# A change to a kernel

A Trainium2 kernel in raw Bass. Each change is traced through the code before it is run; then its result is given, and at the end why.

## The inputs

From the reference program:

~~~python
kernel_name = 'mk_adaln_d1_jaxref_r8_b1b5b4'
~~~

The reference program's inputs, by name, type and shape:

~~~text
L0_attn_x: float32 [4, 1024, 128]
L0_attn_ln_gamma: float32 [128]
L0_attn_ln_beta: float32 [128]
L0_attn_W_in: float32 [512, 128]
L0_attn_conv_w: float32 [256, 1, 4]
L0_attn_conv_b: float32 [256]
L0_attn_W_out: float32 [128, 256]
L0_attn_A: float32 [16, 16]
L0_attn_Bm: float32 [16, 256]
L0_attn_Cm: float32 [16, 256]
L0_ffn_router_w1: float32 [128, 128]
L0_ffn_router_w2: float32 [128, 16]
L0_ffn_w1: float32 [16, 128, 256]
L0_ffn_w2: float32 [16, 128, 256]
L0_ffn_w3: float32 [16, 256, 128]
L0_c: float32 [4, 128]
L0_wmod: float32 [128, 768]
~~~

## The kernel

This version passes the check below. Parts that the changes do not touch are left out, as marked.

~~~python
from contextlib import ExitStack
import concourse.bass as bass
from concourse import mybir
F32 = mybir.dt.float32
BF16 = mybir.dt.bfloat16
U32 = mybir.dt.uint32
I32 = mybir.dt.int32
ALU = mybir.AluOpType
ACT = mybir.ActivationFunctionType
P = 128
STEPS = 8
LN_EPS = 1e-5
CAPACITY = 32
CONV_TAPS = 4
LOWEST = -3.4028234e38
class Order:
    def __init__(self, eng, sem):
        self.eng, self.sem, self.at = eng, sem, 0
    def after(self, ins):
        self.at += 1
        ins.then_inc(self.sem, 1)
        self.eng.wait_ge(self.sem, self.at)
def adaln_block(nc, x, vectors, w_mod, w_in_t, w_in_x, w_out_t, a_pair, c_m, b_m_t, router_w1,
                router_w2, w1, w2, w3, out):
    B, L, D = x.shape
    CH = L // STEPS
    INNER = w_in_t.shape[1] // 2
    M = INNER // P
    S = a_pair.shape[0]
    E, _, DFF = w1.shape
    FH = DFF // P
    G = 4
    NG = E // G
    HALF = STEPS // 2
    W = HALF * CH
    UNITS = 2 * B
    SLOTS = 8
    PAD = (STEPS - 1) * S
    assert CH == P and D == P and M == 2 and STEPS * S == P and G * CAPACITY == P and W == 512
    assert B == 4 and CH == 2 * STEPS * STEPS and E <= 32
    x_rows = x.rearrange("b (c j) d -> b c (j d)", j=STEPS)
    out_rows = out.rearrange("b (c j) d -> b c (j d)", j=STEPS)
    norm_rows = nc.dram_tensor("norm_rows", [B * L, D], F32, kind="Internal").ap()
    norm_by_chunk = norm_rows.rearrange("(b c j) d -> b c (j d)", b=B, j=STEPS)
    with ExitStack() as ctx:
        def sb(name, shape, dt=F32):
            return ctx.enter_context(nc.sbuf_tensor(name, shape, dt))
        def sem(name):
            return ctx.enter_context(nc.semaphore(name))
        bank = [ctx.enter_context(nc.psum_tensor(f"bank{i}", [P, W], F32)) for i in range(8)]
        ident = sb("ident", [P, P])
# ... lines 52 to 66 left out
        r1 = sb("r1", [P, P])
        r2 = sb("r2", [P, 2, 2 * E])
# ... lines 69 to 97 left out
        gate_z = sb("gate_z", [P, M, B, STEPS * CH])
# ... lines 99 to 105 left out
        xhat3 = sb("xhat3", [P, 2, HALF, D])
        h2_t = sb("h2_t", [P, 2, W])
        routed = xs
# ... lines 109 to 136 left out
        slot_row = sb("slot_row", [P, NG * B], U32)
        def over(base, at, dt, *shape):
            n = 1
            for d in shape:
                n *= d
            flat = base[:, :, :, :].rearrange("p m b t -> p (m b t)")
            size = 2 if dt == BF16 else 4
            ap = flat[:, at // 4:(at + n * size) // 4]
            ap = ap if dt == F32 else ap.bitcast(dt)
            names = "abcdef"[:len(shape)]
            return ap.rearrange(f"p ({' '.join(names)}) -> p {' '.join(names)}",
                                **dict(zip(names[1:], shape[1:]))), at + n * size
        onehot, _ = over(conv, 0, BF16, NG, B, STEPS * CH)
        picked, at = over(gate_z, 0, F32, NG, B, D)
        picked_t, at = over(gate_z, at, F32, 2, G, B, CAPACITY)
        silu_g, at = over(gate_z, at, F32, 2, FH * P)
        hidden = xn_t[:, 1].rearrange("p (q f) t -> p q f t", q=G)
        value, at = over(gate_z, at, F32, B, D)
        rest, at = over(gate_z, at, F32, B, D)
        parts, at = over(gate_z, at, BF16, NG, 3, B, D)
# ... lines 157 to 159 left out
        in_c, in_r1, in_r2 = sem("in_c"), sem("in_r1"), sem("in_r2")
# ... lines 161 to 178 left out
        xz_mm, u_ready, xz_read = sem("xz_mm"), sem("u_ready"), sem("xz_read")
# ... lines 180 to 183 left out
        sc_mm, sc_read, y_ready = sem("sc_mm"), sem("sc_read"), sem("y_ready")
        out_mm, x1_ready = sem("out_mm"), sem("x1_ready")
        xhat3_ready, stored = sem("xhat3_ready"), [sem("stored0"), sem("stored1")]
        tr3_done, h2_ready, router_mm, routed_ready = (
            sem("tr3_done"), sem("h2_ready"), sem("router_mm"), sem("routed_ready"))
        logits_mm, logits_ready = sem("logits_mm"), sem("logits_ready")
# ... lines 190 to 192 left out
        slots_mm, slots_ready = sem("slots_mm"), sem("slots_ready")
        picked_in = [sem(f"picked_in{g}") for g in range(NG)]
        ptr_done, pickt_ready = sem("ptr_done"), sem("pickt_ready")
        ffn_mm, silu_g_ready, hidden_ready = sem("ffn_mm"), sem("silu_g_ready"), sem("hidden_ready")
        eout_mm, value_ready = sem("eout_mm"), sem("value_ready")
        hi_ready, mid_ready, lo_ready, rest_ready = (
            sem("hi_ready"), sem("mid_ready"), sem("lo_ready"), sem("rest_ready"))
        onehot_ready = sem("onehot_ready")
        scatter_mm, final_ready = sem("scatter_mm"), sem("final_ready")
# ... lines 202 to 204 left out
        y_bank, small_bank = bank[6], bank[7]
        sc_bank, out_bank, tr3_bank, router_bank = bank[2:4], bank[4], bank[0], bank[1]
        logit_bank, other_bank = bank[5], bank[6]
        ptr_bank, slot_bank, ffn_bank, eout_bank = bank[0], (bank[1], bank[7]), bank[2:4], bank[4]
        scatter_bank = [bank[5], bank[6], bank[7]]
        VAR1 = [1, 2] + [b + 2 for b in range(2, B)]
        VAR2 = [3] + [B + b + 1 for b in range(1, B)]
        H_READY = [[1, None]] + [[2 * b, 2 * b + 1] for b in range(1, B)]
        POW = (0, 6, 9)
        block = ctx.enter_context(nc.Block())
        @block.sync
        def _(sp):
# ... lines 217 to 226 left out
            sp.dma_start(wout_t[:, :, :], w_out_t).then_inc(in_wout, 16)
            sp.dma_start(r1[:, :], router_w1).then_inc(in_r1, 16)
            sp.wait_ge(const_ready, 4)
            for j in range(STEPS):
                sp.dma_start(c_block[S * j:S * (j + 1), j, :], c_m).then_inc(in_c, 16)
            sp.dma_start(r2[:, 0, 0:E], router_w2).then_inc(in_r2, 16)
            sp.dma_start(r2[:, 1, E:2 * E], router_w2).then_inc(in_r2, 16)
            def load_expert(e):
                s = e % SLOTS
                sp.dma_start(experts[:, s, 0:DFF], w1[e]).then_inc(in_expert[s], 16)
                sp.dma_start(experts[:, s, DFF:2 * DFF], w2[e]).then_inc(in_expert[s], 16)
                sp.dma_start(experts[:, s, 2 * DFF:].rearrange("p (f d) -> p f d", f=FH), w3[e]).then_inc(
                    in_expert[s], 16)
            for e in range(SLOTS):
                load_expert(e)
            for n in range(UNITS):
                b, hf = n // 2, n % 2
                sp.wait_ge(xhat3_ready, n + 1)
                sp.dma_start(norm_by_chunk[b][:, hf * W:(hf + 1) * W],
                             xhat3[:, hf].rearrange("p j d -> p (j d)")).then_inc(stored[hf], 16)
            for e in range(SLOTS, E):
                if e % G == 0:
# ... lines 249 to 264 left out
            def power(kind, b, j0, n, count):
                pool.wait_ge(var_ready, count)
                r = rstd[:, kind, b, j0:j0 + n]
                ins = pool.tensor_tensor(r, var[:, kind, b, j0:j0 + n], minus_half[:, 0:n], ALU.pow)
                if kind != 1:
                    order.after(ins)
                    ins = pool.tensor_tensor(neg_shift[:, kind, b, j0:j0 + n], neg_mean[:, kind, b, j0:j0 + n], r,
                                             ALU.mult)
                ins.then_inc(rstd_ready, 1)
# ... lines 274 to 286 left out
            def per_row(table, b, n):
                return table[:, b, 0:D].unsqueeze(1).to_broadcast([P, n, D])
            def modulated(b):
                pool.wait_ge(mod_ready, b + 1)
                for hf in range(1 if b == 0 else 2):
                    pool.wait_ge(xhat_ready, 2 * b + hf + 1)
                    tiles = slice(hf * HALF, (hf + 1) * HALF)
                    order.after(pool.tensor_tensor(hs[:, b, tiles], xhat[:, tiles, :], per_row(scale_a, b, HALF),
                                                   ALU.mult))
                    pool.tensor_tensor(hs[:, b, tiles], hs[:, b, tiles], per_row(shift_a, b, HALF), ALU.add
                                       ).then_inc(h_ready, 1)
            def base(b):
                pool.wait_ge(xn_ready, 2 * (b + 1))
                pool.wait_ge(gates_ready, 1)
                order.after(pool.tensor_tensor(hs[:, b], hs[:, b], per_row(gates, b, STEPS), ALU.mult))
                pool.tensor_tensor(hs[:, b], hs[:, b], xs[:, b], ALU.add).then_inc(base_ready, 1)
# ... lines 303 to 340 left out
        def _(act):
            def norm(kind, dst, src, b, j0, n, ready):
                act.wait_ge(rstd_ready, ready)
                for j in range(n):
                    ins = act.activation(dst(j), src(j), ACT.Identity, scale=rstd[:, kind, b, j0 + j:j0 + j + 1],
                                         bias=neg_shift[:, kind, b, j0 + j:j0 + j + 1])
                return ins
            def first_norm(b):
                for hf in range(2):
                    if b == 1 and hf == 1:
                        act.wait_ge(h0_ready, 1)
                    elif b > 0:
                        act.wait_ge(h_ready, H_READY[b - 1][hf])
                    norm(0, lambda j: xhat[:, hf * HALF + j, :], lambda j: xs[:, b, hf * HALF + j, :], b, hf * HALF,
                         HALF, VAR1[b]).then_inc(xhat_ready, 1)
            def silu_conv(b):
                act.wait_ge(conv_done, b + 1)
                act.activation(conv[:, 0, b], conv[:, 0, b], ACT.Silu).then_inc(silu_done, 1)
            def power_step(r, k):
                n = 1 << k
                act.wait_ge(pow_mm, POW[r] + k + 1)
                ins = act.activation(powers[:, r, (n + 1) * S:(2 * n + 1) * S], small_bank[0:S, 0:n * S], ACT.Copy)
                if n == 4 and r < 2:
                    act.activation(powers[:, r + 1, S:2 * S], small_bank[0:S, 3 * S:4 * S], ACT.Copy)
                    ins = act.activation(plain[:, r + 1, 0, :], small_bank[0:S, 4 * S:5 * S], ACT.Copy)
                elif n < 4:
                    ins = act.activation(plain[:, r, k + 1, :], small_bank[0:S, n * S:(n + 1) * S], ACT.Copy)
                ins.then_inc(pow_ready, 1)
# ... lines 369 to 394 left out
            for b in range(B):
# ... lines 396 to 420 left out
                for hf in range(2):
                    n += 1
                    act.wait_ge(xz_mm, n)
                    act.activation(conv[:, 1, b, hf * W:(hf + 1) * W], xz_bank[(n - 1) % 4][:, :], ACT.Silu,
                                   bias=conv_b[:, 1:2]).then_inc(xz_read, 1)
                for k in range(2 * M):
                    hf, m = k // M, k % M
                    n += 1
                    act.wait_ge(xz_mm, n)
                    act.activation(gate_z[:, m, b, hf * W:(hf + 1) * W], xz_bank[(n - 1) % 4][:, :],
                                   ACT.Tanh, scale=0.5).then_inc(xz_read, 1)
# ... lines 432 to 440 left out
            def third_norm(k):
                b, hf = k // 2, k % 2
                if k >= 2:
                    act.wait_ge(tr3_done, k - 1)
                    act.wait_ge(stored[hf], 16 * (k // 2))
                norm(2, lambda j: xhat3[:, hf, j, :], lambda j: hs[:, b, hf * HALF + j, :], b, hf * HALF, HALF,
                     2 * B + k + 1).then_inc(xhat3_ready, 1)
            def second_modulation(k):
                b, hf = k // 2, k % 2
                act.wait_ge(tr3_done, k + 1)
                if k >= 2:
                    act.wait_ge(router_mm, k - 1)
                act.activation(h2_t[:, hf, :], tr3_bank[:, :], ACT.Identity, scale=mod_b[:, 1, b:b + 1],
                               bias=mod_b[:, 0, b:b + 1]).then_inc(h2_ready, 1)
            def router_silu(k):
                b, hf = k // 2, k % 2
                act.wait_ge(router_mm, k + 1)
                act.wait_ge(base_ready, B)
                act.activation(routed[:, b, hf * HALF:(hf + 1) * HALF, :],
                               router_bank[:, :].rearrange("p (j c) -> p j c", c=CH), ACT.Silu
                               ).then_inc(routed_ready, 1)
            for n in range(1, UNITS + 3):
                if n >= 3:
                    router_silu(n - 3)
                if 2 <= n <= UNITS + 1:
                    second_modulation(n - 2)
                if n <= UNITS:
                    third_norm(n - 1)
            act.wait_ge(max_ready, 1)
# ... lines 470 to 474 left out
            def chosen_norm(g):
                act.wait_ge(ptr_done, g + 1)
                if g >= 2:
                    act.wait_ge(ffn_mm, G * (g - 1))
                for b in range(B):
                    ins = act.activation(picked_t[:, g % 2, :, b, :],
                                         ptr_bank[:, b * P:(b + 1) * P].rearrange("p (q c) -> p q c", q=G),
                                         ACT.Identity, scale=mod_b[:, 1, b:b + 1], bias=mod_b[:, 0, b:b + 1])
                ins.then_inc(pickt_ready, 1)
            def part(g, i):
                if i == 0:
                    act.wait_ge(value_ready, g + 1)
                    act.activation(parts[:, g, 0], value, ACT.Copy).then_inc(hi_ready, 1)
                elif i == 1:
                    act.wait_ge(rest_ready, 2 * g + 1)
                    act.activation(parts[:, g, 1], rest, ACT.Copy).then_inc(mid_ready, 1)
                else:
                    act.wait_ge(rest_ready, 2 * g + 2)
                    act.activation(parts[:, g, 2], rest, ACT.Copy).then_inc(lo_ready, 1)
            chosen_norm(0)
            for e in range(E):
                g, q = e // G, e % G
                act.wait_ge(ffn_mm, e + 1)
                if e >= 2:
                    act.wait_ge(hidden_ready, e - 1)
                act.activation(silu_g[:, e % 2, :], ffn_bank[e % 2][:, 0:FH * P], ACT.Silu
                               ).then_inc(silu_g_ready, 1)
                if g >= 1 and q >= 2:
                    part(g - 1, q - 2)
# ... lines 504 to 511 left out
        def _(pe):
            pe.wait_ge(in_wmod, 16)
            for b in range(B):
                pe.wait_ge(cond_rows_ready, b + 1)
                pe.matmul(xz_bank[b][:, 0:3 * D], cond_rows[:, b, :], wmod[:, 0:3 * D], start=True, stop=True)
                pe.matmul(xz_bank[b][:, 3 * D:4 * D], cond_rows[:, b, :], wmod[:, 5 * D:6 * D], start=True,
                          stop=True).then_inc(mod_mm, 1)
            pe.matmul(small_bank[:, 0:B], wmod[:, 3 * D:4 * D], cond_s[:, :], start=True, stop=True)
            pe.matmul(small_bank[:, B:2 * B], wmod[:, 4 * D:5 * D], cond_s[:, :], start=True, stop=True
                      ).then_inc(mod_mm, 1)
            def power_product(r, k):
                tb, n = powers[:, r, :], 1 << k
                pe.wait_ge(pow_ready, POW[r] + k + 1)
                pe.matmul(small_bank[0:S, 0:n * S], plain[:, r, k, :], tb[:, S:(n + 1) * S], start=True, stop=True)
                pe.matmul(small_bank[0:S, n * S:(n + 1) * S], tb[:, n * S:(n + 1) * S], plain[:, r, k, :],
                          start=True, stop=True).then_inc(pow_mm, 1)
            for k in range(3):
                power_product(0, k)
# ... lines 530 to 536 left out
            pe.wait_ge(pow_ready, 5)
            pe.matmul(small_bank[:, 0:P], bin_w[:, :], powers[:, 0, 0:P], start=True, stop=True).then_inc(pow_mm, 1)
            def tap_product(b, hf, s, dest):
                inputs = xn_t[:, b % 2]
                w = w_taps[:, CONV_TAPS - 1 - s, :]
                out_t = dest[:, :].rearrange("p (j c) -> p j c", c=CH)
                last = s == CONV_TAPS - 1
                first = hf * HALF
                if hf == 1 or s == 0:
                    return pe.matmul(out_t, w, inputs[:, first - s:first - s + HALF, :], start=(s == 0), stop=last)
                pe.matmul(out_t[:, s:, :], w, inputs[:, 0:HALF - s, :], start=False, stop=False)
                return pe.matmul(out_t[:, 0:s, 1:], w, inputs[:, STEPS - s:, 0:CH - 1], start=False, stop=last)
# ... lines 549 to 552 left out
            def scan_product(k):
                pe.wait_ge(scan_step, k + 1)
                if k == 0:
                    pe.wait_ge(pow_ready, 14)
                    pe.wait_ge(const_ready, 6)
                    for i in range(STEPS):
                        ins = pe.matmul(small_bank[:, 0:B * 16], last_pad[:, 0, PAD - S * i:PAD - S * i + P],
                                        y1v[:, :, :, i], start=(i == 0), stop=(i == STEPS - 1))
                elif k == 1:
                    for i in range(STEPS):
                        ins = pe.matmul(small_bank[:, 64:64 + 2 * B], last_pad[:, 1, PAD - S * i:PAD - S * i + P],
                                        y2v[:, :, :, i], start=(i == 0), stop=(i == STEPS - 1))
                elif k == 2:
                    ins = pe.matmul(small_bank[0:S, 72:72 + B], ident[:, PAD:P], y3[:, :, 0], start=True, stop=True)
                elif k == 3:
                    ins = pe.matmul(small_bank[:, 76:76 + B], powers[:, 2, S:], carry3[:, :], start=True, stop=True)
                elif k == 4:
                    for i in range(STEPS):
                        n = 2 if i < STEPS - 1 else 1
                        ins = pe.matmul(c2[:, :, i + 1:i + 1 + STEPS * (n - 1) + 1:STEPS],
                                        ident[:, S * i:S * (i + 1)], y3[:, :, 0:n], start=True, stop=True)
                elif k == 5:
                    ins = pe.matmul(small_bank[:, 192:192 + 16 * B], powers[:, 1, S:],
                                    carry2[:, :, :].rearrange("p b C -> p (b C)"), start=True, stop=True)
                elif k == 6:
                    for i in range(STEPS):
                        n = 16 if i < STEPS - 1 else 15
                        ins = pe.matmul(c1[:, :, i + 1:i + 1 + STEPS * (n - 1) + 1:STEPS],
                                        ident[:, S * i:S * (i + 1)], y2[:, :, 0:n], start=True, stop=True)
                else:
                    ins = pe.matmul(tr_bank[1][:, :], powers[:, 0, S:], carry1[:, :, :].rearrange("p b C -> p (b C)"),
                                    start=True, stop=True)
                ins.then_inc(scan_mm, 1)
            pe.wait_ge(in_win, 16)
            for b in range(B):
# ... lines 588 to 595 left out
                if b == 0:
                    pe.wait_ge(pow_ready, 6)
                    pe.wait_ge(diag_ready, 1)
                    pe.matmul(small_bank[:, :], win_x[:, 1, :], tap_diag, start=True, stop=True).then_inc(pow_mm, 1)
                n = 8 * b
                def take_bank(n):
                    if n >= 4:
                        pe.wait_ge(xz_read, n - 3)
                    elif n == 0:
                        pe.wait_ge(raw_ready, B)
                    return xz_bank[n % 4]
                for hf in range(2):
                    pe.wait_ge(xnt_ready, 2 * b + hf + 1)
                    pe.matmul(take_bank(n)[:, :], win_t[:, 0:P], xn_t[:, b % 2, hf * HALF:(hf + 1) * HALF, :],
                              start=True, stop=True).then_inc(xz_mm, 1)
                    n += 1
                if b == 0:
# ... lines 613 to 618 left out
                for hf in range(2):
                    dest = take_bank(n)
                    for s in range(CONV_TAPS):
                        ins = tap_product(b, hf, s, dest)
                    ins.then_inc(xz_mm, 1)
                    n += 1
                    if b == B - 1:
                        scan_product(hf)
                for k in range(2 * M):
                    hf, m = k // M, k % M
                    pe.matmul(take_bank(n)[:, :], win_t[:, INNER + m * P:INNER + (m + 1) * P],
                              xn_t[:, b % 2, hf * HALF:(hf + 1) * HALF, :], start=True, stop=True
                              ).then_inc(xz_mm, 1)
                    n += 1
                    if b in (1, 2) and k < 3:
                        power_product(b, k)
                    if b == B - 1:
                        scan_product(2 + k)
                if b == 2:
                    pe.wait_ge(pow_ready, 13)
                    pe.wait_ge(const_ready, 7)
                    for r in (1, 2):
                        ins = pe.matmul(small_bank[:, (r - 1) * P:r * P], select_last[:, :],
                                        powers[:, r, 0:P], start=True, stop=True)
                    ins.then_inc(pow_mm, 1)
            scan_product(6)
            scan_product(7)
            pe.wait_ge(in_c, 16 * STEPS)
            pe.wait_ge(xz_read, 8 * B)
            for n in range(UNITS + 3):
                if n < UNITS:
                    b, hf = n // 2, n % 2
                    if n == 0:
                        pe.wait_ge(state_ready, 1)
                    else:
                        pe.wait_ge(sc_read, 2 * n)
                    for m in range(M):
                        for k in range(HALF):
                            ins = pe.matmul(sc_bank[m][:, k * CH:(k + 1) * CH],
                                            c_block[:, hf * HALF + k, m * P:(m + 1) * P], y1[:, b, :],
                                            start=True, stop=True)
                        ins.then_inc(sc_mm, 1)
                if n >= 3:
                    k2 = n - 3
                    pe.wait_ge(h2_ready, k2 + 1)
                    pe.wait_ge(in_r1, 16)
                    if k2 >= 1:
                        pe.wait_ge(routed_ready, k2)
                    pe.matmul(router_bank[:, :], r1[:, :], h2_t[:, k2 % 2, :], start=True, stop=True
                              ).then_inc(router_mm, 1)
                if 1 <= n <= UNITS:
                    k1 = n - 1
                    b = k1 // 2
                    pe.wait_ge(y_ready, 2 * (k1 + 1))
# ... lines 673 to 677 left out
                            ins = pe.matmul(out_bank[:, k * D:(k + 1) * D], y[:, k1 % 2, m, k * P:(k + 1) * P],
                                            wout_g[:, b, m, :], start=(m == 0), stop=(m == M - 1))
                    ins.then_inc(out_mm, 1)
                if 2 <= n <= UNITS + 1:
                    k2 = n - 2
                    pe.wait_ge(xhat3_ready, k2 + 1)
                    if k2 >= 1:
                        pe.wait_ge(h2_ready, k2)
                    for k in range(HALF):
                        ins = pe.transpose(tr3_bank[:, k * P:(k + 1) * P], xhat3[:, k2 % 2, k, :], ident[:, :])
                    ins.then_inc(tr3_done, 1)
            pe.wait_ge(in_r2, 32)
            pe.wait_ge(routed_ready, UNITS)
            for h in range(2):
                for b in range(B):
                    ins = pe.matmul(logit_bank[32 * b:32 * b + 32, :], r2[:, h, :],
                                    routed[:, b, :, h * (CH // 2):(h + 1) * (CH // 2)], start=(h == 0), stop=(h == 1))
            ins.then_inc(logits_mm, 1)
            pe.wait_ge(const_ready, 14)
            pe.wait_ge(found_ready, 1)
            pe.matmul(other_bank[:, 0:2 * CAPACITY], next_half[:, :], found[:, :], start=True, stop=True
                      ).then_inc(other_mm, 1)
            pick = ident[:, :].rearrange("p (b r q) -> p q r b", b=B, q=G)
            for what, src in enumerate((best_token, w_top)):
# ... lines 702 to 706 left out
                if what == 0:
                    pe.wait_ge(exp_ready, 1)
                    pe.wait_ge(merged, 1)
                    pe.matmul(other_bank[:, 2 * CAPACITY:2 * CAPACITY + 1], next_half[:, :], half_sum[:, 0:1],
                              start=True, stop=True).then_inc(other_mm, 1)
            def pick_transposes(g):
                pe.wait_ge(picked_in[g], 16 * B)
                if g >= 1:
                    pe.wait_ge(pickt_ready, g)
                for b in range(B):
                    ins = pe.transpose(ptr_bank[:, b * P:(b + 1) * P], picked[:, g, b, :], ident[:, :])
                ins.then_inc(ptr_done, 1)
            def expert_out(g):
                pe.wait_ge(hidden_ready, G * (g + 1))
                if g >= 1:
                    pe.wait_ge(value_ready, g)
                for b in range(B):
                    for f in range(FH):
                        for q in range(G):
                            s = (g * G + q) % SLOTS
                            w3_s = experts[:, s, 2 * DFF + f * D:2 * DFF + (f + 1) * D]
                            ins = pe.matmul(eout_bank[32 * q:32 * q + 32, b * D:(b + 1) * D],
                                            hidden[:, q, f, b * CAPACITY:(b + 1) * CAPACITY], w3_s,
                                            start=(f == 0), stop=(f == FH - 1))
                ins.then_inc(eout_mm, 1)
            pick_transposes(0)
            for e in range(E):
                g, q, s = e // G, e % G, e % SLOTS
                pe.wait_ge(in_expert[s], 48 * (e // SLOTS + 1))
                pe.wait_ge(pickt_ready, g + 1)
                if e >= 2:
                    pe.wait_ge(hidden_ready, e - 1)
                for half in range(2):
                    for f in range(FH):
                        at = half * DFF + f * P
                        ins = pe.matmul(ffn_bank[e % 2][:, (half * FH + f) * P:(half * FH + f + 1) * P],
                                        experts[:, s, at:at + P], picked_t[:, g % 2, q], start=True,
                                        stop=True)
                ins.then_inc(ffn_mm, 1)
                if q == 0 and g >= 1:
                    expert_out(g - 1)
                if q == 1 and g + 1 < NG:
                    pick_transposes(g + 1)
            expert_out(NG - 1)
            def scatter(n, g):
                b, hf = n // 2, n % 2
                for k in range(HALF):
                    j = hf * HALF + k
                    for i in range(3):
                        ins = pe.matmul(scatter_bank[n % 3][:, k * D:(k + 1) * D],
                                        onehot[:, g, b, j * CH:(j + 1) * CH], parts[:, g, i, b, :],
                                        start=(g == 0 and k == 0 and i == 0),
                                        stop=(g == NG - 1 and k == HALF - 1 and i == 2))
                return ins
            AHEAD = 3
            pe.wait_ge(onehot_ready, NG * B)
            pe.wait_ge(lo_ready, NG - 1)
            for n in range(AHEAD):
                for g in range(NG - 1):
                    scatter(n, g)
            pe.wait_ge(lo_ready, NG)
            for n in range(AHEAD):
                scatter(n, NG - 1).then_inc(scatter_mm, 1)
            for n in range(AHEAD, UNITS):
                pe.wait_ge(final_ready, n - 2)
                for g in range(NG):
                    ins = scatter(n, g)
                ins.then_inc(scatter_mm, 1)
        @block.vector
        def _(dve):
            order = Order(dve, dve_order)
            dve.memset(ones[:, :], 1.0).then_inc(ones_ready, 1)
            def ln_stats(kind, src, stats, b, j0, n):
# ... lines 780 to 796 left out
                dve.scalar_tensor_tensor(out=var[:, kind, b, j0:j0 + n], in0=gap2, scalar=0.25, in1=m2,
                                         op0=ALU.mult, op1=ALU.add).then_inc(var_ready, 1)
            def second_norm(b):
                dve.wait_ge(rstd_ready, VAR2[b])
                if b > 0:
                    dve.wait_ge(tr_done, 2 * b)
                for j in range(STEPS):
                    ins = dve.tensor_scalar(xn[:, j, :], hs[:, b, j, :], neg_mean[:, 1, b, j:j + 1],
                                            rstd[:, 1, b, j:j + 1], ALU.add, ALU.mult)
                    if j % HALF == HALF - 1:
                        ins.then_inc(xn_ready, 1)
            def stats_a(b):
                dve.wait_ge(in_x[b], 16)
                ln_stats(0, lambda j: xs[:, b, j, :], st1, b, 0, STEPS)
            def conv_tap(b, s):
                if s == 1:
                    dve.wait_ge(xz_read, 8 * b + 2)
                else:
                    dve.wait_ge(tap_done, 2 * b + s - 1)
                acc = conv[:, 0, b].rearrange("p (j c) -> p j c", c=CH)
                w = conv_w[:, CONV_TAPS - 1 - s:CONV_TAPS - s]
                dve.scalar_tensor_tensor(out=acc[:, s:, :], in0=u[:, 0:STEPS - s, 1:], scalar=w,
                                         in1=acc[:, s:, :], op0=ALU.mult, op1=ALU.add)
                dve.scalar_tensor_tensor(out=acc[:, 0:s, :], in0=u[:, STEPS - s:, 0:CH], scalar=w,
                                         in1=acc[:, 0:s, :], op0=ALU.mult, op1=ALU.add
                                         ).then_inc(tap_done if s < CONV_TAPS - 1 else conv_done, 1)
# ... lines 823 to 842 left out
            for b in range(B):
# ... lines 844 to 852 left out
                if b == 0:
# ... lines 854 to 859 left out
                    dve.scalar_tensor_tensor(out=raw, in0=gate_sign, scalar=-1.0, in1=gate_size, op0=ALU.add,
                                             op1=ALU.mult).then_inc(gates_ready, 1)
                    dve.wait_ge(gates_ready, 1)
            dve.wait_ge(in_wout, 16)
# ... lines 864 to 868 left out
            def columns(t):
                return t[:, :, :].rearrange("p b C -> p (b C)")
            dve.wait_ge(scan_in, B)
            dve.tensor_copy(columns(y1), y_bank[:, :]).then_inc(scan_step, 1)
            conv_tap(B - 1, 1)
            dve.wait_ge(scan_mm, 1)
            dve.tensor_copy(columns(y2), small_bank[:, 0:16 * B]).then_inc(scan_step, 1)
            conv_tap(B - 1, 2)
            dve.wait_ge(scan_mm, 2)
            dve.tensor_copy(columns(y3), small_bank[:, 64:64 + 2 * B]).then_inc(scan_step, 1)
            conv_tap(B - 1, 3)
            dve.wait_ge(scan_mm, 3)
            dve.tensor_copy(carry3[:, :], small_bank[0:S, 72:72 + B]).then_inc(scan_step, 1)
            dve.wait_ge(scan_mm, 4)
            dve.tensor_tensor(y3[:, :, 1], y3[:, :, 1], small_bank[:, 76:76 + B], ALU.add).then_inc(scan_step, 1)
            dve.wait_ge(scan_mm, 5)
            dve.wait_ge(const_ready, 10)
            dve.tensor_copy(carry2[:, :, 1:], small_bank[0:S, 128:128 + 16 * B].rearrange(
                "p (b C) -> p b C", b=B)[:, :, 1:]).then_inc(scan_step, 1)
            dve.wait_ge(scan_mm, 6)
            dve.tensor_tensor(columns(y2), columns(y2), small_bank[:, 192:192 + 16 * B], ALU.add).then_inc(scan_step, 1)
            dve.wait_ge(scan_mm, 7)
            dve.tensor_copy(carry1[:, :, 1:], tr_bank[0][0:S, :].rearrange("p (b C) -> p b C", b=B)[:, :, 1:]
                            ).then_inc(scan_step, 1)
            dve.wait_ge(scan_mm, 8)
            dve.tensor_tensor(columns(y1), columns(y1), tr_bank[1][:, :], ALU.add).then_inc(state_ready, 1)
            dve.wait_ge(const_ready, 13)
            order.after(dve.tensor_scalar(lane[:, :], lane[:, :], E, None, ALU.bitwise_and))
            order.after(dve.tensor_scalar(half_start[:, :], lane[:, :], float(L // 2 // E), None, ALU.mult))
            for n in range(UNITS + 1):
                if n < UNITS:
# ... lines 900 to 905 left out
                    for m in range(M):
                        dve.wait_ge(sc_mm, 2 * n + m + 1)
                        dve.tensor_tensor(conv[:, m, b, cols], conv[:, m, b, cols], sc_bank[m][:, :],
                                          ALU.add).then_inc(sc_read, 1)
                        dve.wait_ge(sc_read, 2 * n + m + 1)
                        dve.scalar_tensor_tensor(out=y[:, n % 2, m, :], in0=gate_z[:, m, b, cols], scalar=1.0,
                                                 in1=conv[:, m, b, cols], op0=ALU.add, op1=ALU.mult
                                                 ).then_inc(y_ready, 1)
                if 1 <= n <= UNITS:
# ... lines 915 to 918 left out
                    rows = hs[:, b, hf * HALF:(hf + 1) * HALF, :].rearrange("p j d -> p (j d)")
                    dve.tensor_tensor(rows, rows, out_bank[:, :], ALU.add).then_inc(x1_ready, 1)
                    dve.wait_ge(x1_ready, k1 + 1)
                    ln_stats(2, lambda j: hs[:, b, hf * HALF + j, :], st1, b, hf * HALF, HALF)
# ... lines 923 to 944 left out
            order.after(dve.tensor_tensor(best_token[:, :], best_token[:, :], keep[:, :], ALU.mult))
            dve.tensor_tensor(best_token[:, :], best_token[:, :], other_token, ALU.add).then_inc(weights_ready, 1)
            dve.tensor_copy(half_max[:, 0:1], found[:, 0:1])
            order.after(dve.tensor_copy(half_max[:, 1:2], other_bank[:, 0:1]))
# ... lines 949 to 952 left out
            dve.tensor_tensor(slot_row[:, :], slot_bank[0][:, 0:NG * B], batch_row[:, :, :].rearrange("p g b -> p (g b)"),
                              ALU.add).then_inc(slots_ready, 1)
            dve.tensor_copy(slot_at[:, 0, :], slot_bank[0][:, 0:NG * B])
            dve.wait_ge(merged, 1)
            dve.tensor_scalar(neg_max[:, 1:2], neg_max[:, 1:2], -1.0, None, ALU.mult).then_inc(max_ready, 1)
            dve.wait_ge(other_mm, 2)
            order.after(dve.tensor_copy(half_sum[:, 1:2], other_bank[:, 2 * CAPACITY:2 * CAPACITY + 1]))
# ... lines 960 to 967 left out
            dve.wait_ge(slots_mm, 2)
            dve.tensor_copy(slot_at[:, 1, :], slot_bank[1][:, 0:NG * B]).then_inc(slots_ready, 1)
            dve.wait_ge(slots_ready, 2)
            def one_hot(t):
                dve.tensor_scalar(onehot[:, t // B, t % B, :], token_of[:, :, :].rearrange("p j c -> p (j c)"),
                                  slot_at[:, 0, t:t + 1], None, ALU.is_equal).then_inc(onehot_ready, 1)
            def expert_value(g):
                dve.wait_ge(eout_mm, g + 1)
                if g >= 1:
                    dve.wait_ge(lo_ready, g)
                for b in range(B):
                    ins = dve.scalar_tensor_tensor(out=value[:, b, :], in0=eout_bank[:, b * D:(b + 1) * D],
                                                   scalar=slot_at[:, 1, g * B + b:g * B + b + 1],
                                                   in1=gates[:, b, D:2 * D], op0=ALU.mult, op1=ALU.mult)
                ins.then_inc(value_ready, 1)
            for e in range(E):
                g, q = e // G, e % G
                one_hot(e)
                dve.wait_ge(silu_g_ready, e + 1)
                if e >= G and q == 0:
                    dve.wait_ge(eout_mm, g)
                dve.tensor_tensor(hidden[:, q].rearrange("p f t -> p (f t)"), silu_g[:, e % 2, :],
                                  ffn_bank[e % 2][:, FH * P:2 * FH * P], ALU.mult).then_inc(hidden_ready, 1)
                if g >= 1 and q == 1:
                    expert_value(g - 1)
            expert_value(NG - 1)
            for n in range(UNITS):
                b, hf = n // 2, n % 2
                dve.wait_ge(scatter_mm, n + 1)
                rows = hs[:, b, hf * HALF:(hf + 1) * HALF, :].rearrange("p j d -> p (j d)")
                dve.tensor_tensor(rows, rows, scatter_bank[n % 3][:, :], ALU.add).then_inc(final_ready, 1)
def kernel(**inputs):
    import numpy as np
    import concourse.bacc as bacc
    from concourse.bass_utils import run_bass_kernel_spmd
    a = {n: np.ascontiguousarray(v) for n, v in inputs.items()}
    t = np.ascontiguousarray
    d = a["L0_attn_x"].shape[-1]
    inner = a["L0_attn_conv_w"].shape[0]
    m = inner // d
    vectors = np.concatenate([
        a["L0_c"].T, a["L0_attn_ln_gamma"][:, None], a["L0_attn_ln_beta"][:, None],
        a["L0_attn_conv_b"].reshape(m, d).T,
        a["L0_attn_conv_w"].reshape(m, d, -1).transpose(1, 0, 2).reshape(d, -1)], axis=1)
    arrays = dict(
        x=a["L0_attn_x"], vectors=t(vectors), w_mod=a["L0_wmod"],
        w_in_t=t(a["L0_attn_W_in"].T),
        w_in_x=t(a["L0_attn_W_in"][:inner].reshape(m, d, d).transpose(1, 0, 2)),
        w_out_t=t(a["L0_attn_W_out"].T.reshape(m, d, d).transpose(1, 0, 2)),
        a_pair=t(np.stack([a["L0_attn_A"], a["L0_attn_A"].T], axis=1)),
        c_m=a["L0_attn_Cm"],
        b_m_t=t(a["L0_attn_Bm"].T.reshape(m, d, -1).transpose(1, 0, 2)),
        router_w1=a["L0_ffn_router_w1"], router_w2=a["L0_ffn_router_w2"],
        w1=a["L0_ffn_w1"], w2=a["L0_ffn_w2"],
        w3=t(a["L0_ffn_w3"].reshape(a["L0_ffn_w3"].shape[0], -1, d, d).transpose(0, 2, 1, 3)),
    )
    nc = bacc.Bacc("TRN2", target_bir_lowering=False, num_devices=1)
    args = {n: nc.dram_tensor(f"in_{n}", v.shape, mybir.dt.from_np(v.dtype), kind="ExternalInput").ap()
            for n, v in arrays.items()}
    out = nc.dram_tensor("out_0", arrays["x"].shape, F32, kind="ExternalOutput").ap()
    adaln_block(nc, out=out, **args)
    r = run_bass_kernel_spmd(nc, [{f"in_{n}": v for n, v in arrays.items()}], core_ids=[0])
    return r.results[0]["out_0"]
~~~

## The check

Each version is built for the chip and then run in the instruction-level simulator with its race detector on. The run must end, and the outputs must be finite and agree with the reference within bounds. A version can fail by a data race, a semaphore race, a deadlock, NaN or inf, wrong values, a read of memory that it has not written, or a refusal by the build. The simulator fills memory that was never written with NaN and refuses most reads of bytes that still belong to an earlier tile.

## Change 1, to the kernel above

~~~diff
--- before.py
+++ after.py
@@ -34,6 +34,7 @@
     HALF = STEPS // 2
     W = HALF * CH
     UNITS = 2 * B
+    FFN_BUFS = 3
     SLOTS = 8
     PAD = (STEPS - 1) * S
     assert CH == P and D == P and M == 2 and STEPS * S == P and G * CAPACITY == P and W == 512
@@ -149,7 +150,7 @@
         onehot, _ = over(conv, 0, BF16, NG, B, STEPS * CH)
         picked, at = over(gate_z, 0, F32, NG, B, D)
         picked_t, at = over(gate_z, at, F32, 2, G, B, CAPACITY)
-        silu_g, at = over(gate_z, at, F32, 2, FH * P)
+        silu_g, at = over(gate_z, at, F32, FFN_BUFS, FH * P)
         hidden = xn_t[:, 1].rearrange("p (q f) t -> p q f t", q=G)
         value, at = over(gate_z, at, F32, B, D)
         rest, at = over(gate_z, at, F32, B, D)
@@ -205,8 +206,8 @@
         y_bank, small_bank = bank[6], bank[7]
         sc_bank, out_bank, tr3_bank, router_bank = bank[2:4], bank[4], bank[0], bank[1]
         logit_bank, other_bank = bank[5], bank[6]
-        ptr_bank, slot_bank, ffn_bank, eout_bank = bank[0], (bank[1], bank[7]), bank[2:4], bank[4]
-        scatter_bank = [bank[5], bank[6], bank[7]]
+        ptr_bank, slot_bank, ffn_bank, eout_bank = bank[0], (bank[1], bank[7]), bank[1:4], bank[4]
+        scatter_bank = bank[5:8] + bank[1:4] + [bank[0], bank[4]]
         VAR1 = [1, 2] + [b + 2 for b in range(2, B)]
         VAR2 = [3] + [B + b + 1 for b in range(1, B)]
         H_READY = [[1, None]] + [[2 * b, 2 * b + 1] for b in range(1, B)]
@@ -459,11 +460,11 @@
                 act.activation(routed[:, b, hf * HALF:(hf + 1) * HALF, :],
                                router_bank[:, :].rearrange("p (j c) -> p j c", c=CH), ACT.Silu
                                ).then_inc(routed_ready, 1)
-            for n in range(1, UNITS + 3):
-                if n >= 3:
-                    router_silu(n - 3)
-                if 2 <= n <= UNITS + 1:
-                    second_modulation(n - 2)
+            for n in range(1, UNITS + 4):
+                if n >= 4:
+                    router_silu(n - 4)
+                if 3 <= n <= UNITS + 2:
+                    second_modulation(n - 3)
                 if n <= UNITS:
                     third_norm(n - 1)
             act.wait_ge(max_ready, 1)
@@ -495,9 +496,9 @@
             for e in range(E):
                 g, q = e // G, e % G
                 act.wait_ge(ffn_mm, e + 1)
-                if e >= 2:
-                    act.wait_ge(hidden_ready, e - 1)
-                act.activation(silu_g[:, e % 2, :], ffn_bank[e % 2][:, 0:FH * P], ACT.Silu
+                if e >= FFN_BUFS:
+                    act.wait_ge(hidden_ready, e - FFN_BUFS + 1)
+                act.activation(silu_g[:, e % FFN_BUFS, :], ffn_bank[e % FFN_BUFS][:, 0:FH * P], ACT.Silu
                                ).then_inc(silu_g_ready, 1)
                 if g >= 1 and q >= 2:
                     part(g - 1, q - 2)
@@ -620,10 +621,13 @@
                     dest = take_bank(n)
                     for s in range(CONV_TAPS):
                         ins = tap_product(b, hf, s, dest)
-                    ins.then_inc(xz_mm, 1)
+                        if b == B - 1 and hf * CONV_TAPS + s >= 2:
+                            if s == CONV_TAPS - 1:
+                                ins.then_inc(xz_mm, 1)
+                            scan_product(hf * CONV_TAPS + s - 2)
+                    if b < B - 1:
+                        ins.then_inc(xz_mm, 1)
                     n += 1
-                    if b == B - 1:
-                        scan_product(hf)
                 for k in range(2 * M):
                     hf, m = k // M, k % M
                     pe.matmul(take_bank(n)[:, :], win_t[:, INNER + m * P:INNER + (m + 1) * P],
@@ -632,8 +636,8 @@
                     n += 1
                     if b in (1, 2) and k < 3:
                         power_product(b, k)
-                    if b == B - 1:
-                        scan_product(2 + k)
+                    if b == B - 1 and k < 2:
+                        scan_product(6 + k)
                 if b == 2:
                     pe.wait_ge(pow_ready, 13)
                     pe.wait_ge(const_ready, 7)
@@ -641,31 +645,39 @@
                         ins = pe.matmul(small_bank[:, (r - 1) * P:r * P], select_last[:, :],
                                         powers[:, r, 0:P], start=True, stop=True)
                     ins.then_inc(pow_mm, 1)
-            scan_product(6)
-            scan_product(7)
             pe.wait_ge(in_c, 16 * STEPS)
             pe.wait_ge(xz_read, 8 * B)
-            for n in range(UNITS + 3):
+            def logits_of(b):
+                for h in range(2):
+                    ins = pe.matmul(logit_bank[32 * b:32 * b + 32, :], r2[:, h, :],
+                                    routed[:, b, :, h * (CH // 2):(h + 1) * (CH // 2)], start=(h == 0), stop=(h == 1))
+                return ins
+            for n in range(UNITS + 4):
                 if n < UNITS:
                     b, hf = n // 2, n % 2
                     if n == 0:
                         pe.wait_ge(state_ready, 1)
-                    else:
-                        pe.wait_ge(sc_read, 2 * n)
                     for m in range(M):
+                        if n > 0:
+                            pe.wait_ge(sc_read, 2 * n + m - 1)
                         for k in range(HALF):
                             ins = pe.matmul(sc_bank[m][:, k * CH:(k + 1) * CH],
                                             c_block[:, hf * HALF + k, m * P:(m + 1) * P], y1[:, b, :],
                                             start=True, stop=True)
                         ins.then_inc(sc_mm, 1)
-                if n >= 3:
-                    k2 = n - 3
-                    pe.wait_ge(h2_ready, k2 + 1)
+                if n >= 4:
+                    k4 = n - 4
+                    pe.wait_ge(h2_ready, k4 + 1)
                     pe.wait_ge(in_r1, 16)
-                    if k2 >= 1:
-                        pe.wait_ge(routed_ready, k2)
-                    pe.matmul(router_bank[:, :], r1[:, :], h2_t[:, k2 % 2, :], start=True, stop=True
+                    if k4 >= 1:
+                        pe.wait_ge(routed_ready, k4)
+                    pe.matmul(router_bank[:, :], r1[:, :], h2_t[:, k4 % 2, :], start=True, stop=True
                               ).then_inc(router_mm, 1)
+                if n == UNITS + 2:
+                    pe.wait_ge(in_r2, 32)
+                    pe.wait_ge(routed_ready, UNITS - 2)
+                    for b in range(B - 1):
+                        logits_of(b)
                 if 1 <= n <= UNITS:
                     k1 = n - 1
                     b = k1 // 2
@@ -678,21 +690,16 @@
                             ins = pe.matmul(out_bank[:, k * D:(k + 1) * D], y[:, k1 % 2, m, k * P:(k + 1) * P],
                                             wout_g[:, b, m, :], start=(m == 0), stop=(m == M - 1))
                     ins.then_inc(out_mm, 1)
-                if 2 <= n <= UNITS + 1:
-                    k2 = n - 2
-                    pe.wait_ge(xhat3_ready, k2 + 1)
-                    if k2 >= 1:
-                        pe.wait_ge(h2_ready, k2)
+                if 3 <= n <= UNITS + 2:
+                    k3 = n - 3
+                    pe.wait_ge(xhat3_ready, k3 + 1)
+                    if k3 >= 1:
+                        pe.wait_ge(h2_ready, k3)
                     for k in range(HALF):
-                        ins = pe.transpose(tr3_bank[:, k * P:(k + 1) * P], xhat3[:, k2 % 2, k, :], ident[:, :])
+                        ins = pe.transpose(tr3_bank[:, k * P:(k + 1) * P], xhat3[:, k3 % 2, k, :], ident[:, :])
                     ins.then_inc(tr3_done, 1)
-            pe.wait_ge(in_r2, 32)
             pe.wait_ge(routed_ready, UNITS)
-            for h in range(2):
-                for b in range(B):
-                    ins = pe.matmul(logit_bank[32 * b:32 * b + 32, :], r2[:, h, :],
-                                    routed[:, b, :, h * (CH // 2):(h + 1) * (CH // 2)], start=(h == 0), stop=(h == 1))
-            ins.then_inc(logits_mm, 1)
+            logits_of(B - 1).then_inc(logits_mm, 1)
             pe.wait_ge(const_ready, 14)
             pe.wait_ge(found_ready, 1)
             pe.matmul(other_bank[:, 0:2 * CAPACITY], next_half[:, :], found[:, :], start=True, stop=True
@@ -729,17 +736,32 @@
                                             hidden[:, q, f, b * CAPACITY:(b + 1) * CAPACITY], w3_s,
                                             start=(f == 0), stop=(f == FH - 1))
                 ins.then_inc(eout_mm, 1)
+            def scatter(n, g):
+                b, hf = n // 2, n % 2
+                pe.wait_ge(lo_ready, g + 1)
+                for k in range(HALF):
+                    j = hf * HALF + k
+                    for i in range(3):
+                        ins = pe.matmul(scatter_bank[n][:, k * D:(k + 1) * D],
+                                        onehot[:, g, b, j * CH:(j + 1) * CH], parts[:, g, i, b, :],
+                                        start=(g == 0 and k == 0 and i == 0),
+                                        stop=(g == NG - 1 and k == HALF - 1 and i == 2))
+                return ins
+            EARLY, AHEAD = 3, 5
+            pe.wait_ge(onehot_ready, NG * B)
             pick_transposes(0)
             for e in range(E):
                 g, q, s = e // G, e % G, e % SLOTS
                 pe.wait_ge(in_expert[s], 48 * (e // SLOTS + 1))
                 pe.wait_ge(pickt_ready, g + 1)
-                if e >= 2:
-                    pe.wait_ge(hidden_ready, e - 1)
+                if e == 0:
+                    pe.wait_ge(slots_ready, 2)
+                if e >= FFN_BUFS:
+                    pe.wait_ge(hidden_ready, e - FFN_BUFS + 1)
                 for half in range(2):
                     for f in range(FH):
                         at = half * DFF + f * P
-                        ins = pe.matmul(ffn_bank[e % 2][:, (half * FH + f) * P:(half * FH + f + 1) * P],
+                        ins = pe.matmul(ffn_bank[e % FFN_BUFS][:, (half * FH + f) * P:(half * FH + f + 1) * P],
                                         experts[:, s, at:at + P], picked_t[:, g % 2, q], start=True,
                                         stop=True)
                 ins.then_inc(ffn_mm, 1)
@@ -747,28 +769,19 @@
                     expert_out(g - 1)
                 if q == 1 and g + 1 < NG:
                     pick_transposes(g + 1)
+                if q == G - 1 and g >= 2:
+                    for n in range(EARLY):
+                        scatter(n, g - 2)
             expert_out(NG - 1)
-            def scatter(n, g):
-                b, hf = n // 2, n % 2
-                for k in range(HALF):
-                    j = hf * HALF + k
-                    for i in range(3):
-                        ins = pe.matmul(scatter_bank[n % 3][:, k * D:(k + 1) * D],
-                                        onehot[:, g, b, j * CH:(j + 1) * CH], parts[:, g, i, b, :],
-                                        start=(g == 0 and k == 0 and i == 0),
-                                        stop=(g == NG - 1 and k == HALF - 1 and i == 2))
-                return ins
-            AHEAD = 3
-            pe.wait_ge(onehot_ready, NG * B)
-            pe.wait_ge(lo_ready, NG - 1)
             for n in range(AHEAD):
-                for g in range(NG - 1):
+                if n == EARLY:
+                    pe.wait_ge(hidden_ready, E)
+                for g in range(NG - 2 if n < EARLY else 0, NG - 1):
                     scatter(n, g)
-            pe.wait_ge(lo_ready, NG)
             for n in range(AHEAD):
                 scatter(n, NG - 1).then_inc(scatter_mm, 1)
+            pe.wait_ge(value_ready, NG)
             for n in range(AHEAD, UNITS):
-                pe.wait_ge(final_ready, n - 2)
                 for g in range(NG):
                     ins = scatter(n, g)
                 ins.then_inc(scatter_mm, 1)
@@ -871,12 +884,12 @@
             dve.wait_ge(scan_in, B)
             dve.tensor_copy(columns(y1), y_bank[:, :]).then_inc(scan_step, 1)
             conv_tap(B - 1, 1)
+            conv_tap(B - 1, 2)
             dve.wait_ge(scan_mm, 1)
             dve.tensor_copy(columns(y2), small_bank[:, 0:16 * B]).then_inc(scan_step, 1)
-            conv_tap(B - 1, 2)
+            conv_tap(B - 1, 3)
             dve.wait_ge(scan_mm, 2)
             dve.tensor_copy(columns(y3), small_bank[:, 64:64 + 2 * B]).then_inc(scan_step, 1)
-            conv_tap(B - 1, 3)
             dve.wait_ge(scan_mm, 3)
             dve.tensor_copy(carry3[:, :], small_bank[0:S, 72:72 + B]).then_inc(scan_step, 1)
             dve.wait_ge(scan_mm, 4)
@@ -980,14 +993,17 @@
                                                    scalar=slot_at[:, 1, g * B + b:g * B + b + 1],
                                                    in1=gates[:, b, D:2 * D], op0=ALU.mult, op1=ALU.mult)
                 ins.then_inc(value_ready, 1)
+            for t in range((NG - 1) * B):
+                one_hot(t)
             for e in range(E):
                 g, q = e // G, e % G
-                one_hot(e)
+                if g == 0:
+                    one_hot((NG - 1) * B + q)
                 dve.wait_ge(silu_g_ready, e + 1)
                 if e >= G and q == 0:
                     dve.wait_ge(eout_mm, g)
-                dve.tensor_tensor(hidden[:, q].rearrange("p f t -> p (f t)"), silu_g[:, e % 2, :],
-                                  ffn_bank[e % 2][:, FH * P:2 * FH * P], ALU.mult).then_inc(hidden_ready, 1)
+                dve.tensor_tensor(hidden[:, q].rearrange("p f t -> p (f t)"), silu_g[:, e % FFN_BUFS, :],
+                                  ffn_bank[e % FFN_BUFS][:, FH * P:2 * FH * P], ALU.mult).then_inc(hidden_ready, 1)
                 if g >= 1 and q == 1:
                     expert_value(g - 1)
             expert_value(NG - 1)
@@ -995,7 +1011,7 @@
                 b, hf = n // 2, n % 2
                 dve.wait_ge(scatter_mm, n + 1)
                 rows = hs[:, b, hf * HALF:(hf + 1) * HALF, :].rearrange("p j d -> p (j d)")
-                dve.tensor_tensor(rows, rows, scatter_bank[n % 3][:, :], ALU.add).then_inc(final_ready, 1)
+                dve.tensor_tensor(rows, rows, scatter_bank[n][:, :], ALU.add).then_inc(final_ready, 1)
 def kernel(**inputs):
     import numpy as np
     import concourse.bacc as bacc
~~~

### Trace

1. The hunks in order.
   - `FFN_BUFS = 3`, and `silu_g` grows to three slots inside `gate_z`.
   - `ffn_bank` becomes `bank[1:4]`; `scatter_bank` becomes banks 5, 6, 7, 1, 2, 3, 0, 4.
   - ACT's third-norm pipeline has one more stage (`n-4`, `n-3`).
   - ACT's expert loop indexes `e % FFN_BUFS` and waits `hidden_ready >= e-2`.
   - PE's scan products for b=3 move between tap products and the first two gate matmuls.
   - PE's attention loop runs `UNITS + 4` trips, `sc_read` is waited per m, and logits for b=0..2 are issued at n=10.
   - `scatter` moves ahead of the expert loop with a `lo_ready` wait inside. `pe.wait_ge(onehot_ready, NG * B)` moves in front of `pick_transposes(0)`. `slots_ready` is waited at e=0, early scatters are added, and the `final_ready` wait goes.
   - DVE's `conv_tap` calls shift, `one_hot` is split, and `hidden` and the final add use the new indices.

2. Sizes. The output `logit_bank[32*b:32*b+32]` has the 2E columns of `r2` as its partitions, so E=16 and NG=4. `hidden` splits 8 tiles as `(q f)` with q=4, so FH=2. `gate_z` holds 2·4·1024·4 = 32768 bytes. The pieces are picked 8192, picked_t 4096, silu_g 3·256·4 = 3072, value 2048, rest 2048 and parts 4·3·4·128·2 = 12288, in total 31744. The printed pieces fit with 1024 bytes spare. Lines 157 to 159 are left out and are not judged.

3. Scan. Does the new interleaving block? For b=3, hf=0, s=2 gives `scan_product(0)`, which needs `scan_step` 1 from the copy after `scan_in`. At s=3 `xz_mm` is incremented, then `scan_product(1)` needs `scan_step` 2. DVE reaches that after `conv_tap(3,1)`, which waits `xz_read >= 26`, and after `conv_tap(3,2)`, which waits `tap_done >= 7`. The two u matmuls (n=24, 25) were issued before the taps, so 26 can come. hf=1 issues scans 2 to 5, and k=0,1 issue 6 and 7. DVE's steps there wait only on `scan_mm` in order, plus constants. The chain advances. The tap accumulation is in an xz bank while the scan products write their own banks. The `xz_bank` and `tr_bank` definitions are left out, so disjointness is taken no further.

4. Attention loop. Trip n=3: PE does sc(3), out(2) and transpose k3=0, needing `xhat3_ready` 1 from ACT's trip 1. ACT's trip 3 waits `tr3_done` 1 for `second_modulation(0)`, then again for `third_norm(2)`. Trip n=6: PE's router k4=2 needs `h2_ready` 3 (ACT trip 5) and `routed_ready` 2 (ACT trip 5). Its transpose k3=3 needs `h2_ready` 3. ACT's trip 6 waits `router_mm` 3, then `tr3_done` 4, then `router_mm` 2, all issued by PE within trip 6. Trip n=10: router k4=6 needs `routed_ready` 6, and the early logits need the same 6. Trip 11 gives router k4=7, and ACT's last trip, n=11, closes it. The slots of `xhat3` are guarded by `tr3_done >= k-1`, and those of `h2_t` by `router_mm >= k-1`. Each logit quadrant runs h=0 then h=1, so its group stays whole.

5. `sc_read` per m: for n=1, m=0 the wait is 1 and for m=1 it is 2. DVE increments once per m after reading `sc_bank[m]`, so each bank is free when it is overwritten.

6. Bank 1 as an FFN bank. Its last earlier readers are `router_silu` (covered by `routed_ready >= UNITS`) and DVE's reads of `slot_bank[0]`. The second read, `dve.tensor_copy(slot_at[:, 0, :], ...)`, has no increment, but the `slots_ready` increment to 2 is attached to a later DVE instruction. The Trainium skill's PSUM page calls the VectorE queue strict FIFO, and `order.after` waits also stand in between. PE's `wait_ge(slots_ready, 2)` at e=0 covers it.

7. One-hot counts. The moved wait stands before any expert matmul:
   `pe.wait_ge(onehot_ready, NG * B)` → 16, then `pick_transposes(0)`.
   What does DVE supply before it needs something from PE? `for t in range((NG - 1) * B): one_hot(t)` gives t=0..11, count 12. Then at e=0, g=0: `one_hot((NG - 1) * B + q)` is t=12, count 13. The next line is `dve.wait_ge(silu_g_ready, e + 1)`, that is 1.

8. Who raises `silu_g_ready` to 1? ACT does, after `act.wait_ge(ffn_mm, e + 1)` with e=0, that is `ffn_mm >= 1`. ACT also runs `chosen_norm(0)` first, which waits `ptr_done >= 1`. Both `ptr_done` (in `pick_transposes(0)`) and `ffn_mm` come from PE instructions after the `onehot_ready` wait. PE waits for 16 with the count at 13. One-hots 13, 14 and 15 come only at e=1, 2 and 3 on DVE, behind `silu_g_ready` 1, 2 and 3. The circle is PE → DVE → ACT → PE.

9. Could another engine supply the missing three? The old DVE loop called `one_hot(e)` for all 16 values, and old PE waited for 16 only after all its expert matmuls. The new calls are the same 16 in number. The printed code has no other increment of `onehot_ready`, and a hidden one would have made the old wait loose against its 16 writers. The gap does not depend on E either: (NG-1)·B+1 is below NG·B whenever B=4.

10. Remaining places. FFN WAR: e=3 reuses bank 1 after `hidden_ready >= 1`, and ACT uses the same count for `silu_g`. Scatter banks 1 to 3 appear from n=3: bank 1 is written after `hidden_ready >= E`. Banks 2 and 3 follow it. Banks 0 and 4 appear at n=6, 7. `value_ready >= NG` covers bank 4's reader, and the last `pickt_ready` wait covers bank 0. Each n now has its own bank, which accounts for the removed `final_ready` wait. Early scatters of g-2 are issued at q=3, after `part(g-2, 2)`, which ACT issues at q=3 of group g-1. No second fault appears there.

11. Weighing. The space growth and bank reuse close on printed lines. The cycle in steps 7 and 8 has no schedule that avoids it, since every wait is on an in-order queue and the count stops at 13. The forecast is that PE stands at `onehot_ready >= 16`, DVE at `silu_g_ready >= 1` and ACT at `ptr_done >= 1`, and the run never ends.

Verdict before the run: it deadlocks (chance of passing: 2 in 100).

### Result

The version deadlocked.

~~~text
DeadlockException: Deadlock detected!
simulate(): machine quiescent with 32 timeline(s) still parked — deadlock:
  core 0 I-116: parked on SemWait { wait: SyncWait { sync_type: semaphore, id: 188, ant_name: Some("eout_mm"), wait_mode: sem_ge_imm, wait_value: Some(1), wait_reg: None }, receive_overhead_ns: 0 }
  core 0 I-1342: parked on SemWait { wait: SyncWait { sync_type: semaphore, id: 194, ant_name: Some("onehot_ready"), wait_mode: sem_ge_imm, wait_value: Some(16), wait_reg: None }, receive_overhead_ns: 12 }
  core 0 I-2624: parked on SemWait { wait: SyncWait { sync_type: semaphore, id: 186, ant_name: Some("silu_g_ready"), wait_mode: sem_ge_imm, wait_value: Some(1), wait_reg: None }, receive_overhead_ns: 7 }
[cut]
~~~

## Trying a fix

Steps 7 and 8 found this fault: `onehot_ready` at 16 is PE's early wait and `silu_g_ready` at 1 is DVE's, with the count at 13. `eout_mm` at 1 likely belongs to a left-out load wait; the message is cut there. The wait belongs before the first `scatter`, at e=11.

~~~diff
--- before.py
+++ after.py
@@ -749,5 +749,4 @@
                 return ins
             EARLY, AHEAD = 3, 5
-            pe.wait_ge(onehot_ready, NG * B)
             pick_transposes(0)
             for e in range(E):
@@ -771,4 +770,5 @@
                     pick_transposes(g + 1)
                 if q == G - 1 and g >= 2:
+                    pe.wait_ge(onehot_ready, NG * B)
                     for n in range(EARLY):
                         scatter(n, g - 2)
~~~

At e=11 PE has issued `ffn_mm` 12, so ACT and DVE can pass e=3 and bring `onehot_ready` to 16 without anything further from PE. The wait still precedes every read of `onehot`. The new risk is what the deadlock hid: the early `lo_ready` waits, whose producers are partly left out, and the reused banks. Expert group 0 is out at e=4 and its value follows DVE's e=5, so `lo_ready` 1 should be reachable, and the bank waits cover the printed readers. Chance of passing: 88 in 100.

The patched version passed the check.

The run confirms that the cycle is gone and that no second fault shows in the simulator; the patched version was not run on a chip. The patch cures the fault and keeps the early scatters. It asks for all 16 one-hots at e=11, though the early scatters there read only t=0 and t=1. PE's `hidden_ready >= 9` at e=11 already puts DVE past all 16 calls, so this wait asks nothing more of DVE, and at e=15 it is repeated when met. Issuing all 16 ahead of DVE's expert loop is another place. The source of the `eout_mm` wait remains a guess at left-out lines.

## Why change 1 failed

A wait must not precede, on its own engine, work that the incrementer needs before it can reach the awaited count; the rule follows from the code. Before the change, the full-count wait stood after PE's expert loop, where every `one_hot(e)` call could be reached. A chip would hang too (not run): the Trainium skill's page on debugging hangs lists unsatisfiable semaphore waits as a cause.

The trace in hindsight. The forecast was right for the right cause: steps 7 and 8 decided it.

Step 10 is false in "`part(g-2, 2)`, which ACT issues at q=3 of group g-1". The call is `part(g - 1, q - 2)`, made in ACT's group g, so at q=3 of group g-1 it gives part 1 of group g-2. Part 2 is issued in left-out lines. The early scatters wait `lo_ready >= g + 1`, so the data are ordered. Whether that wait can always be met was not shown by the trace; the patched version, which keeps those scatters, settles it for the simulator.

Step 4 is false in a detail, "all issued by PE within trip 6": PE raises `router_mm` to 3 and `tr3_done` to 4 in trip 6, but `router_mm` reached 2 in trip 5, with router k4=1. The wait is met all the same.

Step 3 is false in "DVE's steps there wait only on `scan_mm` in order, plus constants". `scan_product(2)` needs `scan_step` 3, and before that copy DVE runs `conv_tap(B - 1, 3)`, which waits `tap_done >= 8`. DVE's own `conv_tap(B - 1, 2)` supplies that count, so the chain still advances.

Step 3 left bank disjointness open on left-out definitions, and step 9 reasoned about hidden increments without seeing those lines.

To carry over. When a semaphore wait is moved earlier on one engine, or its increments are moved later on the producer, count how many increments the producer reaches before it needs, directly or through another engine, something that the waiting engine issues only after the wait. That count must be at least the awaited one.
